# A change to a kernel

A Trainium2 kernel in raw Bass. Each change is traced through the code before it is run; then its result is given, and at the end why.

## The inputs

From the reference program:

~~~python
kernel_name = 'mk_conv_attn_hybrid_d4_conv_nhwc256_r4_23a715'
~~~

The reference program's inputs, by name, type and shape:

~~~text
x: float32 [4, 16, 16, 64]
L0_conv_wq: float32 [64, 8]
L0_conv_bq: float32 [8]
L0_conv_wk: float32 [64, 8]
L0_conv_bk: float32 [8]
L0_conv_wv: float32 [64, 64]
L0_conv_bv: float32 [64]
L0_conv_wo: float32 [64, 64]
L0_conv_bo: float32 [64]
L1_conv_wq: float32 [64, 64]
L1_conv_bq: float32 [64]
L1_conv_wk: float32 [64, 64]
L1_conv_bk: float32 [64]
L1_conv_wv: float32 [64, 64]
L1_conv_bv: float32 [64]
L1_conv_rpb: float32 [8, 13, 13]
L2_ffn_Wr: float32 [64, 8]
L2_ffn_br: float32 [8]
L2_ffn_W1: float32 [8, 64, 128]
L2_ffn_b1: float32 [8, 128]
L2_ffn_W2: float32 [8, 128, 64]
L2_ffn_b2: float32 [8, 64]
L2_ffn_gamma: float32 [64]
L2_ffn_beta: float32 [64]
L3_attn_att_w: float32 [192]
L3_attn_z_w: float32 [64, 128]
L3_attn_z_b: float32 [64]
L3_attn_r_w: float32 [64, 128]
L3_attn_r_b: float32 [64]
L3_attn_f_w: float32 [64, 128]
L3_attn_f_b: float32 [64]
L3_ffn_gate_w: float32 [64, 8]
L3_ffn_gate_b: float32 [8]
L3_ffn_w1: float32 [8, 64, 256]
L3_ffn_b1: float32 [8, 256]
L3_ffn_w2: float32 [8, 256, 64]
L3_ffn_b2: float32 [8, 64]
~~~

## The kernel

This version passes the check below. Parts that the changes do not touch are left out, as marked.

~~~python
from contextlib import ExitStack
import numpy as np
import concourse.bass as bass
from concourse import mybir
P = 128
B, HW, C = 4, 16, 64
N = HW * HW
TB = N // P
T = B * TB
C1 = C + 1
D0 = C // 8
NH, HD, WIN = 8, 8, 7
# ... lines 13 to 26 left out
E2, F2, TOPK = 8, 128, 2
CAP2 = float(-(-B * N * 5 // (4 * E2)))
# ... lines 29 to 40 left out
AX = mybir.AxisListType
# ... lines 42 to 44 left out
    at, where = 0, {}
# ... lines 46 to 49 left out
CST, CST_W = columns(("ident", P), ("prefix", P), ("pair", C), ("unpair", C), ("rev", T * E3),
                     ("first", T * E3), ("slot", 10), ("expert", T * E3), ("fb1", E3 * 2), ("twice", C), ("fb2", PAIRS), ("half", 2))
# ... lines 52 to 54 left out
def hybrid_kernel(nc, x, xt, w8, w0, wa, w3, w2a, w2b, cst, bias_q, bias_k, lnw, out):
    ctx = ExitStack()
    with ctx:
        def sb(name, shape, dt=F32):
            return ctx.enter_context(nc.sbuf_tensor(name, shape, dt))
        sems = {}
        def sem(name):
            if name not in sems:
                sems[name] = ctx.enter_context(nc.semaphore(name))
            return sems[name]
        bank = [ctx.enter_context(nc.psum_tensor(f"bank{i}", [P, 512], F32)) for i in range(8)]
# ... lines 66 to 68 left out
        Cs = sb("Cs", [P, CST_W])
# ... lines 70 to 73 left out
        half_mem = sb("half_mem", [P, 3328])
        stack_mem = sb("stack_mem", [P, B * NH * N])
        taken = {}
        def view(mem, *shape):
            at = taken.get(id(mem), 0)
            size = int(np.prod(shape[1:]))
            taken[id(mem)] = at + size
            v = mem[0:shape[0], at:at + size]
            if len(shape) == 3:
                return v.rearrange("p (a b) -> p a b", a=shape[1])
            return v.rearrange("p (a b c) -> p a b c", a=shape[1], b=shape[2]) if len(shape) == 4 else v
# ... lines 85 to 92 left out
        biasQb = view16(half_mem, P, NH, TB * SPAN)
        biasQ = view(bias_mem, P, NH, TB * SPAN)
        biasK = view(bias_mem, P, NH, TB * SPAN)
# ... lines 96 to 98 left out
        ident = Cs[:, CST["ident"]]
        X = sb("X", [P, T, C])
# ... lines 101 to 118 left out
        qkr = view(mid_mem, P, B * N)
        part = view16(half_mem, P, 3, B * N)
        Q1 = view(stack_mem, P, N)
        K1 = view(stack_mem, P, NH // QUAD, N)
        QS, KSt = [view16(stack_mem, KS, B - 1, NH, N) for k in range(2)]
        V1 = view(mid_mem, P, T, NH, VW)
        nm1 = sb("nm1", [P, B, NH, TB], BF16)
        U1 = view(mid_mem, P, 3, TB * SPAN)
        P1 = view(mid_mem, P, 2 * QUAD, TB * SPAN)
        CT1 = view(mid_mem, P, 2, 512)
# ... lines 129 to 136 left out
        ln_mv = {s: sb("ln_mv" + s, [P, T, 2]) for s in LN}
        ln_ve = {s: sb("ln_ve" + s, [P, T]) for s in LN}
        ln_rs = {s: sb("ln_rs" + s, [P, T]) for s in LN}
        ln_nm = {s: sb("ln_nm" + s, [P, T]) for s in LN}
        ln_nb = {s: sb("ln_nb" + s, [P, T]) for s in LN}
        ON_ACT = [("b", 0), ("u", 1), ("c", 0), ("d", 0)]
        XN = {s: sb("XN" + s, [P, T, C1]) for s in "abc"}
        XF = {s: sb("XF" + s, [C1, B * N]) for s in "ab"}
        XN["u"], XN["d"] = XN["a"], XN["b"]
        XF["c"], XF["d"] = XF["a"], XF["b"]
        LHSc = G0
        CTc = XT
        rdena = sb("rdena", [P, T])
        nmaxc = sb("nmaxc", [P, T])
        denc = sb("denc", [P, T])
        rdenc = sb("rdenc", [P, T])
        X3 = sb("X3", [P, T, C])
        WAs = sb("WAs", [C1, WA_W])
        W2A = view(half_mem, P, E2, C)
        msum = sb("msum", [C, B])
        mean2 = sb("mean2", [C1, B])
        lg = sb("lg", [B, 8, E2])
        col = sb("col", [B, 10])
        top_i = sb("top_i", [B, 8], U32)
        spread = sb("spread", [B, 2, B, TOPK])
        loads1 = sb("loads1", [B, B])
        ones4 = sb("ones4", [B, P])
        tw = sb("tw", [P, B * TOPK])
        slot_e = sb("slot_e", [1, B * TOPK], I32)
        W1sel = view(stack_mem, C1, B * TOPK, F2)
# ... lines 167 to 175 stand in the diff
        un = view(stack_mem, P, T, C)
        X4 = view(half_mem, P, T, C)
        th = view(stack_mem, P, T, 3 * C)
        gm = view(stack_mem, P, T, 2 * C)
        gs = view(mid_mem, P, T, C)
        X5 = view(bias_mem, P, T, C)
        W3s = view(mid_mem, P, E3, F3)
        W2B = view(mid_mem, P, E3, 2, C)
        mx3 = sb("mx3", [P, T])
        d3 = sb("d3", [P, T, E3])
        ex3 = sb("ex3", [P, T, E3])
        prb = sb("prb", [P, T])
        se3 = sb("se3", [P, T])
        rv3 = sb("rv3", [P, T, E3])
        mr3 = sb("mr3", [P, T])
        ohb = sb("ohb", [P, T, E3], BF16)
        prefixb = sb("prefixb", [P, P], BF16)
        sel3 = sb("sel3", [P, T, 2, E3])
        number = sb("number", [P, T])
        gate3 = sb("gate3", [P, T])
        sid = sb("sid", [P, T])
        iota_f = view(half_mem, P, SLOTS)
        XHL = sb("XHL", [P, T, 2, C], F32R)
        one_hot = sb("one_hot", [P, 4 * T * P], F32R)
        bias_part = one_hot[:, 0:2 * pb].rearrange("p (i h s) -> p i h s", i=2, h=len(PE_HEADS))
        G3 = one_hot[:, 0:3 * SLOTS].rearrange("p (k s) -> p k s", k=3)
        GT = [one_hot[:, k * T * P:(k + 1) * T * P] for k in range(4)] + \
             [XHL[:, :, :, :].rearrange("p t k c -> p (t k c)")]
        XB = view(stack_mem, P, SLOTS)
        H3 = view(bias_mem, P, 4, 2, CAP3)
        YT = view(stack_mem, P, PAIRS * CAP3)
        YHL = sb("YHL", [P, SLOTS // P, 2, C], F32R)
        twice = sb("twice", [P, C], F32R)
# ... lines 209 to 211 left out
        SB = view(bias_mem, P, T * P)
        ZT = XHL[:, :, :, :].rearrange("p t k c -> p (t k c)")
        y3 = view(mid_mem, P, T, C)
        sat3 = view(mid_mem, P, T, C)
        top3 = view(mid_mem, P, T, C)
        wild3 = view(mid_mem, P, T, C)
        Y6 = view(mid_mem, P, T, C)
# ... lines 219 to 252 left out
                    sp.dma_start(o_t[b + k], Y6[:, TB * (b + k):TB * (b + k) + TB, :]) \
                        .then_inc(sem("out_stored"), 16)
            sp.wait_ge(sem("out_stored"), 16 * B)
        @block.sync
        def _(sp):
            sp.dma_start(XT[:, :], xt).then_inc(sem("xt_landed"), 16)
            sp.dma_start(Cs[:, :], cst).then_inc(sem("cst_landed"), 16)
            sp.dma_start(X[:, :, :], x.rearrange("b (q p) c -> p (b q) c", p=P)).then_inc(sem("x_landed"), 16)
            sp.dma_start(biasQ[:, :, :], bias_q).then_inc(sem("biasQ_landed"), 16)
            sp.dma_start(WAs[:, :], wa).then_inc(sem("wa_landed"), 16)
            sp.dma_start(biasK[:, :, :], bias_k).then_inc(sem("biasK_landed"), 16)
            for b in range(1, B):
                store_parts(sp, b, 2, 3)
                store_parts(sp, b, 3, 0)
                load_stack(sp, b)
            sp.wait_ge(sem("x2_done"), B)
            sp.dma_start(W2A[:, :, :], w2a).then_inc(sem("w2a_landed"), 16)
            sp.dma_start(gb[:, :, :], lnw.unsqueeze(0).to_broadcast([P, 2, C])).then_inc(sem("gb_landed"), 16)
            sp.dma_start(W3s[:, :, :], w3).then_inc(sem("w3_landed"), 16)
            sp.dma_start(W2B[:, :, :, :], w2b).then_inc(sem("w2b_landed"), 16)
            final(sp)
        @block.gpsimd
        def _(pool):
            for k, (tile, value) in enumerate([
                    (VX[:, :, C:C1], 1.0), (XN1[C:C1, :], 1.0), (mhalf[:, :], -0.5),
                    (gn_e[C:C1, :, 0], 0.0), (gn_e[C:C1, :, 1], LN_EPS),
                    (V1[:, :, :, HD:VW], 0.0), (V1[:, :, :, HD:HD + 1], 1.0)]):
                if k:
                    pool.wait_ge(sem("pool_const"), k)
                pool.memset(tile, value).then_inc(sem("pool_const"), 1)
            pool.wait_ge(sem("cst_landed"), 16)
            pool.tensor_copy(identb[:, :], ident).then_inc(sem("pool_const"), 1)
# ... lines 285 to 291 stand in the diff
            pool.tensor_copy(prefixb[:, :], Cs[:, CST["prefix"]]).then_inc(sem("later_const"), 1)
            pool.wait_ge(sem("biasQ_landed"), 16)
            pool.tensor_copy(biasQb[:, :, :], biasQ[:, :, :]).then_inc(sem("pool_const"), 1)
            def group_scale(group):
                first, count = NORM_GROUPS[group]
                c = slice(first, first + count)
                pool.wait_ge(sem("gn_v"), group + 1)
                pool.tensor_tensor(gn_r[:, c], gn_v[:, c], mhalf[0:C, c], ALU.pow).then_inc(sem("gn_rstd"), 1)
                pool.wait_ge(sem("gn_rstd"), group + 1)
                pool.tensor_tensor(gn_nb[:, c], gn_g[:, 3 * first + 2 * count:3 * first + 3 * count], gn_r[:, c],
                                   ALU.mult).then_inc(sem("gn_nb"), 1)
            def low_part(b):
                c = slice(b * N, b * N + N)
                pool.wait_ge(sem("qk_mid"), b)
                pool.tensor_tensor(part[:, 2, c], qkr[:, c], part[:, 1, c], ALU.subtract).then_inc(sem("qk_low"), 1)
            group_scale(0)
            group_scale(1)
            low_part(1)
            group_scale(2)
            for b in range(2, B):
                low_part(b)
            pool.wait_ge(sem("biasK_landed"), 16)
            pool.wait_ge(sem("pool_const"), 9)
            some_heads = slice(PE_HEADS[0], NH, PE_HEADS[1] - PE_HEADS[0])
            pool.tensor_copy(bias_part[:, 0, :, :], biasK[:, some_heads, :]).then_inc(sem("bias_part"), 1)
            pool.wait_ge(sem("bias_part"), 1)
            pool.tensor_tensor(bias_rest[:, :, :], biasK[:, some_heads, :], bias_part[:, 0, :, :], ALU.subtract) \
                .then_inc(sem("bias_part"), 1)
            pool.wait_ge(sem("bias_part"), 2)
            pool.tensor_copy(bias_part[:, 1, :, :], bias_rest[:, :, :]).then_inc(sem("bias_part"), 1)
            pool.tensor_copy(identr[:, :], ident).then_inc(sem("bias_part"), 1)
# ... lines 323 to 335 left out
            pool.iota(iota_f[:, :], [[1, SLOTS]], base=1, channel_multiplier=0,
                      allow_small_or_imprecise_dtypes=True).then_inc(sem("later_const"), 1)
# ... lines 338 to 340 left out
            pool.tensor_tensor(X3b[:, :, :], X3[:, :, :], gb[:, 1, :].unsqueeze(1).to_broadcast([P, T, C]), ALU.add) \
# ... lines 342 to 349 left out
            pool.tensor_tensor(SD[:, :, :], ident.unsqueeze(1).to_broadcast([P, T, P]),
                               sid[:, :].unsqueeze(2).to_broadcast([P, T, P]), ALU.mult).then_inc(sem("sd"), 1)
            for h in range(2):
# ... lines 353 to 357 left out
                pool.tensor_tensor(Y6[:, t, :], y3[:, t, :], X5[:, t, :], ALU.add).then_inc(sem("sum3"), 1)
        @block.tensor
        def _(pe):
# ... lines 361 to 378 left out
            def transpose_p(b):
                for k in range(TB):
                    for q in range(TB):
                        last = pe.transpose(bank[6 + b % 2][:, k * N + q * P:k * N + q * P + P],
                                            S_P[:, b, q, k * P:k * P + P], ident)
# ... lines 384 to 428 left out
            def turn_x1(b):
                pe.wait_ge(sem("x1"), b + 1)
                for q in range(TB):
                    last = pe.transpose(bank[X1T_BANK[b]][0:C, q * P:q * P + P], X1[:, TB * b + q, :], ident)
                last.then_inc(sem("x1t_p"), 1)
            def pair(group):
# ... lines 435 to 439 left out
                pe.matmul(dst[0:C, at:at + 2 * count], Cs[0:C1, CST["pair"]],
                          gn_e[:, first:first + count, :].rearrange("c b k -> c (b k)"), start=True, stop=True)
                pe.matmul(dst[0:C, at + 2 * count:at + 3 * count], Cs[0:C, CST["unpair"]],
# ... lines 443 to 482 left out
            def max_bias(n):
# ... lines 484 to 487 left out
                for q in range(TB):
                    pe.matmul(bank[n % 2][:, q * SPAN:q * SPAN + SPAN], identb[:, :],
                              biasQb[:, n % NH, q * SPAN:q * SPAN + SPAN],
                              start=(q == 0), stop=False, skip_group_check=True)
            def max_direct(h, q):
                r = head_rows(h)
                return pe.matmul(bank[h % 2][:, q * SPAN:q * SPAN + SPAN], Q1[r, q * P:q * P + P],
                                 K1[r, h // QUAD, OFF[q]:OFF[q] + SPAN], start=False, stop=(q == TB - 1),
                                 skip_group_check=True)
            def exact_biases(n):
# ... lines 498 to 510 left out
                for k in range(TB):
                    for q in range(TB):
                        lo, hi = max(OFF[k], q * P), min(OFF[k] + SPAN, q * P + P)
                        pe.matmul(bank[2 + n % 2][:, k * SPAN + lo - OFF[k]:k * SPAN + hi - OFF[k]],
                                  nm1[:, b, h, q:q + 1].to_broadcast([P, P]), identb[:, lo - q * P:hi - q * P],
                                  start=(k == 0 and q == 0), stop=False, skip_group_check=True)
                if on_pe(n):
                    for i in range(2):
                        pe.matmul(bank[2 + n % 2][:, 0:TB * SPAN], identr[:, :], bias_part[:, i, PE_HEADS.index(h), :],
                                  start=False, stop=False, skip_group_check=True)
            def exact_direct(h, k):
                r = head_rows(h)
                return pe.matmul(bank[2 + h % 2][:, k * SPAN:k * SPAN + SPAN], K1[r, h // QUAD, k * P:k * P + P],
                                 Q1[r, OFF[k]:OFF[k] + SPAN], start=False, stop=(k == TB - 1),
                                 skip_group_check=True)
# ... lines 526 to 547 left out
            def max_stacked(n):
# ... lines 549 to 552 left out
                for q in range(TB):
                    last = pe.matmul(bank[n % 2][:, q * SPAN:q * SPAN + SPAN], QS[:, b - 1, h, q * P:q * P + P],
                                     KSt[:, b - 1, h, OFF[q]:OFF[q] + SPAN], start=False, stop=(q == TB - 1),
                                     skip_group_check=True)
                last.then_inc(sem("mx1"), 1)
            def exact_stacked(n):
                b, h = divmod(n, NH)
                exact_biases(n)
                for k in range(TB):
                    last = pe.matmul(bank[2 + n % 2][:, k * SPAN:k * SPAN + SPAN], KSt[:, b - 1, h, k * P:k * P + P],
                                     QS[:, b - 1, h, OFF[k]:OFF[k] + SPAN], start=False, stop=(k == TB - 1),
                                     skip_group_check=True)
                last.then_inc(sem("s1"), 1)
            def attend1(quad):
# ... lines 567 to 573 left out
                for k in range(TB):
                    for g in range(QUAD):
                        h = QUAD * half + g
                        last = pe.matmul(bank[4 + b % 2][32 * g:32 * g + VW, c0 + OFF[k]:c0 + OFF[k] + SPAN],
                                         V1[:, TB * b + k, h, :],
                                         P1[:, (b * NH + h) % (2 * QUAD), k * SPAN:k * SPAN + SPAN],
                                         start=(k == 0), stop=(k == TB - 1), skip_group_check=True)
                last.then_inc(sem("av1"), 1)
            def turn1(b):
# ... lines 583 to 587 left out
                for q in range(TB):
                    for g in range(2):
                        j = q * 2 + g
                        last = pe.transpose(bank[6][:, j * P:j * P + P],
                                            CT1[:, b % 2, g * N + q * P:g * N + q * P + P], ident)
# ... lines 593 to 624 left out
            def features(s, b, i):
                normed(pe, s, b)
                for q in range(TB):
                    last = pe.transpose(bank[i][0:C, q * P:q * P + P], XN[s][:, TB * b + q, 0:C], ident)
                last.then_inc(sem(s + "_xf_p"), 1)
            def self_attention_c(lhs, hand_on, warm, middle):
                for i in range(B + 5):
                    keep_warm(warm.get(i, 0), bank[7])
                    if 0 <= i - 2 < B:
# ... lines 634 to 637 left out
                        scores(b, lhs, XF["c"]).then_inc(sem("att_s"), 1)
# ... lines 639 to 658 left out
            def attend_a(b):
                pe.wait_ge(sem("a_exp"), b + 1)
                if b == 0:
                    pe.wait_ge(sem("later_const"), 1)
# ... lines 663 to 669 left out
            for i in range(B + 2):
# ... lines 671 to 679 left out
                if 0 <= i - 1 < B:
                    b = i - 1
                    pe.wait_ge(sem("a_xf"), b + 1)
                    if b == 0:
                        pe.wait_ge(sem("later_const"), 3)
                    if b >= 2:
                        pe.wait_ge(sem("a_exp"), b - 1)
                    scores(b, XF["a"], XF["a"]).then_inc(sem("a_s"), 1)
# ... lines 688 to 693 left out
            pe.wait_ge(sem("mean2"), 1)
            pe.wait_ge(sem("wa_landed"), 16)
            pe.matmul(bank[4][0:B, 0:E2], mean2[:, :], WAs[:, WA["wr"]], start=True, stop=True) \
                .then_inc(sem("pe_routing"), 1)
            keep_warm(WARM["loads"], bank[7])
            pe.wait_ge(sem("r_rw"), 1)
            pe.matmul(bank[5][0:B, 0:E2], loads1[:, :], lg[:, 1, :], start=True, stop=True) \
                .then_inc(sem("pe_routing"), 1)
            keep_warm(WARM["routing"], bank[7])
            pe.wait_ge(sem("r_spread"), 2)
            pe.matmul(bank[6][:, 0:2 * B * TOPK], ones4[:, :], spread[:, :, :, :].rearrange("p a b k -> p (a b k)"),
                      start=True, stop=True).then_inc(sem("pe_routing"), 1)
            keep_warm(WARM["selection"], bank[7])
            for i in range(B + 2):
                if i < B:
                    b = i
                    pe.wait_ge(sem("sel_a"), 2 * b + 1)
                    pe.wait_ge(sem("sel_v"), 2 * b + 1)
                    pe.wait_ge(sem("b_xf"), B)
                    for k in range(TOPK):
                        last = pe.matmul(bank[b][:, k * N:k * N + N], W1sel[:, TOPK * b + k, :],
                                         XF["b"][:, b * N:b * N + N], start=True, stop=True)
                    last.then_inc(sem("up2"), 1)
                if 0 <= i - 1 < B:
                    b = i - 1
                    pe.wait_ge(sem("gelu"), b + 1)
                    pe.wait_ge(sem("sel_a"), 2 * b + 2)
                    pe.wait_ge(sem("sel_v"), 2 * b + 2)
                    if b == 0:
                        pe.wait_ge(sem("r_spread_read"), 2)
# ... lines 724 to 731 stand in the diff
                    pe.wait_ge(sem("ut"), b + 1)
# ... lines 733 to 740 stand in the diff
                if b >= 2:
                    pe.wait_ge(sem("c_lhs"), b - 1)
                pe.matmul(bank[2 + b % 2][0:C1, 0:N], WAs[:, WA["y3"]], XF["c"][:, b * N:b * N + N],
                          start=True, stop=True).then_inc(sem("c_lhs_p"), 1)
            def hand_on_c(b):
                pe.wait_ge(sem("att_ct"), b + 1)
                if b == 0:
                    pe.wait_ge(sem("c_xf"), B)
                if b >= 2:
                    pe.wait_ge(sem("tanh"), 2 * (b - 1))
                for q in range(TB):
                    c = slice(b * N + q * P, b * N + q * P + P)
                    dst = bank[b % 2][:, q * 3 * C:(q + 1) * 3 * C]
                    pe.matmul(dst, XF["c"][:, c], WAs[:, WA["gx"]], start=True, stop=False)
                    last = pe.matmul(dst, CTc[:, c], WAs[:, WA["ga"]], start=False, stop=True)
                last.then_inc(sem("gates"), 1)
            keep_warm(WARM["c_norm"], bank[0])
            pe.wait_ge(sem("gelu"), B)
            self_attention_c(LHSc, hand_on_c, WARM["c_steps"], middle_c)
            for i in range(B + 2):
                if i < B:
                    if i < 2:
                        pe.wait_ge(sem("tanh"), 2 * (i + 3))
                    if i == 0:
                        keep_warm(WARM["d_norm"], bank[7])
                    if i == 2:
                        keep_warm(WARM["d_norm_2"], bank[7])
                    features("d", i, i)
                if i >= 2:
                    pe.wait_ge(sem("d_xf"), i - 1)
                    for t in range(TB * (i - 2), TB * (i - 1)):
                        last = pe.matmul(bank[4][:, t * E3:t * E3 + E3], XF["d"][:, t * P:t * P + P],
                                         WAs[:, WA["gate"]], start=True, stop=True)
            last.then_inc(sem("pe_gating"), 1)
            keep_warm(WARM["first_expert"], bank[7])
            pe.wait_ge(sem("ohb"), 1)
            pe.wait_ge(sem("later_const"), 8)
            flat = ohb[:, :, :].rearrange("p t e -> p (t e)")
            last = pe.matmul(bank[5][:, 0:T * E3], prefixb[:, :], flat, start=True, stop=False, skip_group_check=True)
            for back in range(1, T):
                last = pe.matmul(bank[5][:, back * E3:T * E3], onesb[:, :], flat[:, 0:(T - back) * E3],
                                 start=False, stop=(back == T - 1), skip_group_check=True)
            last.then_inc(sem("pe_gating"), 1)
            keep_warm(WARM["slots"], bank[7])
            chunks = [(0, 512), (512, 512), (1024, 256)]
            for t in range(T):
                pe.wait_ge(sem("g3"), t + 1)
                if t == 0:
                    pe.wait_ge(sem("xl"), 1)
                for c, (at, width) in enumerate(chunks):
                    last = pe.matmul(bank[c][:, 0:width], XHL[:, t, :, :].rearrange("p k c -> p (k c)"),
                                     G3[:, t % 3, at:at + width], start=(t == 0), stop=(t == T - 1))
                last.then_inc(sem("gathered"), 1)
                if t == 4:
                    pe.wait_ge(sem("onesb"), 2)
                    pe.wait_ge(sem("sd"), 1)
                    for h in range(2):
                        last = pe.matmul(bank[6 + h][:, :], onesf[:, :],
                                         SD[:, 4 * h:4 * h + 4, :].rearrange("p t q -> p (t q)"), start=True, stop=True)
                    last.then_inc(sem("sb_p"), 1)
            def turn_y(group):
                first, end = GROUPS[group]
                if group == 0:
                    pe.wait_ge(sem("sb"), 2)
                pe.wait_ge(sem("yt"), group + 2)
                for i in range(first, end):
                    last = pe.transpose(TURN_Y[group][:, (i - first) * P:(i - first) * P + P],
                                        YT[:, i * P:i * P + P], ident)
                last.then_inc(sem("y_turned"), 1)
            def scatter(group):
                first, end = GROUPS[group]
# ... lines 812 to 820 left out
            for q in range(PAIRS + 1):
# ... lines 822 to 836 left out
                if q >= 1:
# ... lines 838 to 846 left out
                    for k in range(2):
                        for r in range(2):
                            last = pe.matmul(bank[f % 2][r * C:r * C + C, 0:CAP3], W2B[:, 2 * f + r, k, :],
                                             H3[:, (2 * f + r) % 4, k, :], start=(k == 0), stop=(k == 1),
                                             skip_group_check=True)
# ... lines 852 to 857 left out
            for h in range(2):
                for q in range(T // 2):
# ... lines 860 to 862 left out
                    last = pe.matmul(bank[h][:, q * C:q * C + C], ZT[:, t * P:t * P + P], twice[:, :],
# ... lines 864 to 866 left out
        def _(act):
# ... lines 868 to 870 left out
            act.activation(A0[:, :], bank[6][0:C1, 0:C1], ACT.Copy, scale=float(D0) ** -0.5) \
# ... lines 872 to 889 left out
            def keys1():
                act.wait_ge(sem("k1_p"), 1)
                for s in range(NH // QUAD):
                    act.activation(K1[:, s, :], bank[6][:, 0:N], ACT.Copy,
                                   scale=Cs[:, CST["half"]][:, s:s + 1]).then_inc(sem("k1"), 1)
# ... lines 895 to 919 left out
            act.activation(wq, wq, ACT.Copy, scale=float(HD) ** -0.5).then_inc(sem("scaled"), 1)
# ... lines 921 to 958 left out
            def attention_act_c(nm, dn, ct, width):
                for i in range(B + 6):
                    if i < B:
                        act.wait_ge(sem("c_xf_p"), i + 1)
                        act.activation(XF["c"][0:C, i * N:i * N + N], bank[i % 2][0:C, 0:N], ACT.Copy) \
# ... lines 964 to 987 left out
                        act.activation(th[:, t, 0:C], g[:, :, 0:C], ACT.Tanh).then_inc(sem("tanh"), 1)
                        act.activation(th[:, t, C:3 * C], g[:, :, C:3 * C], ACT.Tanh, scale=0.5) \
                            .then_inc(sem("tanh"), 1)
            for i in range(B + 1):
                if i < B:
                    act.wait_ge(sem("a_xf_p"), i + 1)
                    act.activation(XF["a"][0:C, i * N:i * N + N], bank[i % 2][0:C, 0:N], ACT.Copy) \
                        .then_inc(sem("a_xf"), 1)
                if i >= 1:
                    b = i - 1
                    act.wait_ge(sem("a_s"), b + 1)
                    act.activation(S_PT[:, b, :, :].rearrange("p k q -> p (k q)"), bank[4 + b % 2][:, :], ACT.Exp,
                                   scale=float(C) ** -0.5).then_inc(sem("a_exp"), 1)
            apply_act("b", X3, 0)
            for b in range(B):
                act.wait_ge(sem("b_xf_p"), b + 1)
                act.activation(XF["b"][0:C, b * N:b * N + N], bank[b][0:C, 0:N], ACT.Copy, accum_out=msum[:, b:b + 1]) \
                    .then_inc(sem("b_xf"), 1)
            act.wait_ge(sem("r_nm"), 1)
            act.activation(lg[:, 0, :], bank[4][0:B, 0:E2], ACT.Exp, bias=col[:, 0:1], accum_out=col[:, 1:2]) \
                .then_inc(sem("r_exp"), 1)
            act.wait_ge(sem("r_nm"), 2)
            act.activation(lg[:, 4, :], lg[:, 3, :], ACT.Exp, bias=col[:, 3:4], accum_out=col[:, 4:5]) \
                .then_inc(sem("r_exp"), 1)
            act.wait_ge(sem("r_nm"), 3)
            act.activation(lg[:, 7, 0:TOPK], lg[:, 6, 0:TOPK], ACT.Exp, bias=col[:, 6:7], accum_out=col[:, 7:8]) \
                .then_inc(sem("r_exp"), 1)
            act.wait_ge(sem("pool_const"), 3)
            act.activation(table[:, :], mhalf[0:1, 0:1], ACT.Gelu).then_inc(sem("table"), 1)
            act.wait_ge(sem("slot_e"), 1)
# ... lines 1018 to 1031 stand in the diff
            apply_act("c", X4, 0)
            attention_act_c(nmaxc, denc, CTc, C1)
            apply_act("d", X5, 0)
            for b in range(B):
                act.wait_ge(sem("d_xf_p"), b + 1)
                act.activation(XF["d"][0:C, b * N:b * N + N], bank[b][0:C, 0:N], ACT.Copy).then_inc(sem("d_xf"), 1)
            for b in range(B):
                normed(act, "d", b)
                act.activation(XHL[:, TB * b:TB * b + TB, 0, :], XN["d"][:, TB * b:TB * b + TB, 0:C], ACT.Copy) \
                    .then_inc(sem("xh"), 1)
            act.wait_ge(sem("d3"), 1)
            act.activation(ex3[:, :, :], d3[:, :, :], ACT.Exp).then_inc(sem("ex3"), 1)
            act.wait_ge(sem("sb_p"), 1)
            for h in range(2):
                act.activation(SB[:, h * 512:h * 512 + 512], bank[6 + h][:, :], ACT.Copy).then_inc(sem("sb"), 1)
            act.wait_ge(sem("gathered"), T)
            for c, at, width in ((0, 0, 512), (2, 1024, 256)):
                act.activation(XB[:, at:at + width], bank[c][:, 0:width], ACT.Copy).then_inc(sem("xb"), 1)
            def y_high(group):
                first, end = GROUPS[group]
                act.wait_ge(sem("y_turned"), group + 1)
                act.activation(YHL[:, 2 * first:2 * end, 0, :],
                               TURN_Y[group][:, 0:(end - first) * P].rearrange("p (j c) -> p j c", c=C), ACT.Copy) \
                    .then_inc(sem("yh"), 1)
            for q in range(PAIRS + 1):
                for e in range(2 * q, min(2 * q + 2, E3)):
                    act.wait_ge(sem("up3"), e + 1)
                    if q >= 2:
                        act.wait_ge(sem("down3"), q - 1)
                    act.activation(H3[:, e % 4, 0, :], UP3[0][e % 2][:, 0:CAP3], ACT.Relu,
                                   bias=Cs[:, CST["fb1"]][:, 2 * e:2 * e + 1]).then_inc(sem("h3"), 1)
                if q == PAIRS - 1:
                    y_high(0)
                if q >= 1:
                    f = q - 1
                    act.wait_ge(sem("down3"), f + 1)
                    act.activation(YT[:, f * CAP3:f * CAP3 + CAP3], bank[f % 2][:, 0:CAP3], ACT.Identity,
                                   bias=Cs[:, CST["fb2"]][:, f:f + 1]).then_inc(sem("yt"), 1)
# ... lines 1070 to 1088 left out
        def _(dve):
# ... lines 1090 to 1101 left out
            def maximum0(b):
                dve.wait_ge(sem("s0"), b + 1)
                dve.tensor_reduce(nmax[:, TB * b:TB * b + TB], bank[4 + b % 2][:, :].rearrange("p (q k) -> p q k", q=TB),
                                  AX.X, ALU.max, negate=True).then_inc(sem("nm0"), 1)
            def update0(b):
# ... lines 1107 to 1111 left out
                for q in range(TB):
                    t = TB * b + q
                    last = dve.scalar_tensor_tensor(
                        out=X1[:, t, :], in0=v[:, q, 0:C], scalar=rden[:, t:t + 1],
                        in1=X[:, t, :], op0=ALU.mult, op1=ALU.add)
# ... lines 1117 to 1120 left out
            def group_moments(group):
# ... lines 1122 to 1128 left out
                dve.tensor_tensor(gn_e[0:C, t, 1], gn_e[0:C, t, 1], gn_sq[:, t], ALU.add).then_inc(sem("gn_e"), 1)
            def group_variance(group):
# ... lines 1131 to 1138 left out
                dve.tensor_tensor(gn_v[:, t], means[:, :, 1], gn_sq[:, t], ALU.add).then_inc(sem("gn_v"), 1)
# ... lines 1140 to 1152 left out
            dve.scalar_tensor_tensor(out=gn_e[0:C, 0, 1:2], in0=gn_e[0:C, 0, 0:1], scalar=gn_e[0:C, 0, 0:1],
                                     in1=gn_e[0:C, 0, 1:2], op0=ALU.mult, op1=ALU.add).then_inc(sem("gn_e"), 1)
# ... lines 1155 to 1159 left out
            dve.tensor_scalar(Q1[:, :], bank[4][:, 0:N], float(HD) ** -0.5, None, ALU.mult).then_inc(sem("q1"), 1)
            group_stats(1)
            group_moments(1)
            def maxima(n):
                dve.wait_ge(sem("mx1"), n + 1)
                dve.tensor_reduce(nm1[:, n // NH, n % NH, :],
                                  bank[n % 2][:, 0:TB * SPAN].rearrange("p (q k) -> p q k", q=TB),
                                  AX.X, ALU.max, negate=True).then_inc(sem("nm1"), 1)
            def biased(n):
# ... lines 1169 to 1173 left out
                dve.tensor_tensor(U1[:, n % 3, :], bank[2 + n % 2][:, 0:TB * SPAN], biasK[:, n % NH, :], ALU.add) \
# ... lines 1175 to 1185 left out
            def finish1_add(b):
                dve.wait_ge(sem("ctx1"), b + 1)
                dve.tensor_tensor(X2[:, TB * b:TB * b + TB, :].rearrange("p q c -> p (q c)"),
                                  ctx1[:, b % 2, :, :, :].rearrange("p j g d -> p (j g d)"),
                                  X1[:, TB * b:TB * b + TB, :].rearrange("p q c -> p (q c)"), ALU.add) \
# ... lines 1191 to 1200 left out
            def aggregate(s, k):
# ... lines 1202 to 1208 left out
                dve.tensor_scalar(ln_ve[s][:, t], ln_mv[s][:, t, 1], LN_EPS, None, ALU.add).then_inc(sem("ln_ve"), 1)
# ... lines 1210 to 1268 left out
            def maxima_c(b):
# ... lines 1270 to 1272 left out
                dve.tensor_reduce(nmaxc[:, t], rows, AX.X, ALU.max, negate=True).then_inc(sem("att_nm"), 1)
            def x3_of(b):
# ... lines 1275 to 1277 left out
                for q in range(TB):
                    t = TB * b + q
                    last = dve.scalar_tensor_tensor(
                        out=X3[:, t, :], in0=v[:, q, 0:C], scalar=rdena[:, t:t + 1],
                        in1=X2[:, t, :], op0=ALU.mult, op1=ALU.add)
# ... lines 1283 to 1295 left out
            dve.tensor_scalar(mean2[0:C, :], msum[:, :], 1.0 / N, None, ALU.mult).then_inc(sem("mean2"), 1)
            dve.wait_ge(sem("pe_routing"), 1)
            dve.tensor_reduce(col[:, 0:1], bank[4][0:B, 0:E2], AX.X, ALU.max, negate=True).then_inc(sem("r_nm"), 1)
# ... lines 1299 to 1306 left out
            dve.tensor_reduce(col[:, 3:4], lg[:, 3, :], AX.X, ALU.max, negate=True).then_inc(sem("r_nm"), 1)
            dve.wait_ge(sem("r_exp"), 2)
            then(dve.reciprocal(col[:, 5:6], col[:, 4:5]))
            then(dve.tensor_scalar(lg[:, 5, :], lg[:, 4, :], col[:, 5:6], None, ALU.mult))
            then(dve.max(lg[:, 6, :], lg[:, 5, :]))
            dve.tensor_scalar(col[:, 6:7], lg[:, 6, 0:1], -1.0, None, ALU.mult).then_inc(sem("r_nm"), 1)
            then(dve.max_index(top_i[:, :], lg[:, 6, :], lg[:, 5, :]))
            id4 = ident[0:B, 0:B].unsqueeze(2).to_broadcast([B, B, TOPK])
            dve.tensor_tensor(spread[:, 1, :, :], top_i[:, 0:TOPK].unsqueeze(1).to_broadcast([B, B, TOPK]), id4,
                              ALU.mult).then_inc(sem("r_spread"), 1)
            dve.wait_ge(sem("r_exp"), 3)
            then(dve.reciprocal(col[:, 8:9], col[:, 7:8]))
            then(dve.tensor_scalar(lg[:, 7, 4:4 + TOPK], lg[:, 7, 0:TOPK], col[:, 8:9], None, ALU.mult))
            dve.tensor_tensor(spread[:, 0, :, :], lg[:, 7, 4:4 + TOPK].unsqueeze(1).to_broadcast([B, B, TOPK]), id4,
                              ALU.mult).then_inc(sem("r_spread"), 1)
            dve.wait_ge(sem("pe_routing"), 3)
            dve.tensor_copy(slot_e[:, :], bank[6][0:1, B * TOPK:2 * B * TOPK]).then_inc(sem("slot_e"), 1)
            dve.tensor_copy(tw[:, :], bank[6][:, 0:B * TOPK]).then_inc(sem("r_spread_read"), 1)
            dve.tensor_copy(chosen[:, :], bank[6][:, B * TOPK:2 * B * TOPK]).then_inc(sem("r_spread_read"), 1)
            dve.wait_ge(sem("slot_e"), 1)
            dve.wait_ge(sem("r_spread_read"), 2)
            dve.wait_ge(sem("w2a_landed"), 16)
            w2flat = W2A[:, :, :].rearrange("p e c -> p (e c)")
            for i in range(1, B * TOPK, TOPK):
                e = dve.value_load(slot_e[0:1, i:i + 1], min_val=0, max_val=E2 - 1)
                dve.tensor_copy(W1sel[:, i, :], WAs[:, bass.ds(e * F2, F2)]).then_inc(sem("sel_v"), 1)
                dve.tensor_scalar(W2sel[:, i, :], w2flat[:, bass.ds(e * C, C)], tw[:, i:i + 1], None, ALU.mult) \
                    .then_inc(sem("sel_v"), 1)
            cube = [C, B * TOPK, E2]
            e_no = Cs[0:C, CST["expert"]].rearrange("p (i e) -> p i e", i=B * TOPK)
            then(dve.tensor_tensor(b2w[:, :, :], e_no, chosen[0:C, :].unsqueeze(2).to_broadcast(cube), ALU.is_equal))
# ... lines 1338 to 1351 stand in the diff
                    b = i - 1
                    dve.wait_ge(sem("u_turned"), b + 1)
                    dve.tensor_tensor(U[:, TB * b:TB * b + TB, :],
                                      bank[6 + b % 2][:, 0:TB * C].rearrange("p (q c) -> p q c", q=TB),
                                      XN["b"][:, TB * b:TB * b + TB, 0:C], ALU.add).then_inc(sem("u"), 1)
                if i == B - 1:
                    stats("u", U, "u", B // 2, 0)
            def x4_of(half):
                t = slice(half * T // 2, (half + 1) * T // 2)
                wide = [P, T // 2, C]
                if half == 0:
                    apply("u", U, half)
                normed(dve, "u", B // 2 * (half + 1) - 1)
                then(dve.tensor_tensor(un[:, t, :], XN["u"][:, t, 0:C], gb[:, 0, :].unsqueeze(1).to_broadcast(wide),
                                       ALU.mult))
                dve.tensor_tensor(X4[:, t, :], un[:, t, :], X3b[:, t, :], ALU.add).then_inc(sem("x4"), 1)
            stats("u", U, "u", B, 1)
            dve.wait_ge(sem("gb_landed"), 16)
            dve.wait_ge(sem("x3b"), 1)
            for half in range(2):
                x4_of(half)
                stats("c", X4, "x4", half + 1, half)
            apply("c", X4, 1)
            def x5_of(b):
                t = slice(TB * b, TB * b + TB)
                dve.wait_ge(sem("tanh"), 2 * b + 2)
                dve.scalar_tensor_tensor(out=gm[:, t, 0:C], in0=th[:, t, C:2 * C], scalar=1.0,
                                         in1=XN["c"][:, t, 0:C], op0=ALU.add, op1=ALU.mult)
                then(dve.scalar_tensor_tensor(out=gm[:, t, C:2 * C], in0=th[:, t, 2 * C:3 * C], scalar=1.0,
                                              in1=th[:, t, 0:C], op0=ALU.add, op1=ALU.mult))
                then(dve.tensor_tensor(gs[:, t, :], gm[:, t, 0:C], gm[:, t, C:2 * C], ALU.add))
                dve.scalar_tensor_tensor(out=X5[:, t, :], in0=gs[:, t, :], scalar=0.5, in1=X4[:, t, :],
                                         op0=ALU.mult, op1=ALU.add).then_inc(sem("x5"), 1)
# ... lines 1385 to 1398 left out
                            .then_inc(sem("c_pn"), 1)
            stats("d", X5, "x5", B // 2, 0)
            x5_of(B - 1)
            stats("d", X5, "x5", B, 1)
            apply("d", X5, 1)
            def per_expert(v):
                return v.unsqueeze(2).to_broadcast([P, T, E3])
            rows = bank[4][:, 0:T * E3].rearrange("p (t e) -> p t e", t=T)
            cnt = bank[5][:, 0:T * E3].rearrange("p (t e) -> p t e", t=T)
            dve.wait_ge(sem("pe_gating"), 1)
            then(dve.tensor_reduce(mx3[:, :], rows, AX.X, ALU.max))
            dve.tensor_tensor(d3[:, :, :], rows, per_expert(mx3[:, :]), ALU.subtract).then_inc(sem("d3"), 1)
            dve.wait_ge(sem("d3"), 1)
            rev = Cs[:, CST["rev"]].rearrange("p (t e) -> p t e", t=T)
            first = Cs[:, CST["first"]].rearrange("p (t e) -> p t e", t=T)
            then(dve.scalar_tensor_tensor(out=rv3[:, :, :], in0=d3[:, :, :], scalar=0.0, in1=rev,
                                          op0=ALU.is_equal, op1=ALU.mult))
            then(dve.tensor_reduce(mr3[:, :], rv3[:, :, :], AX.X, ALU.max))
            dve.tensor_tensor(ohb[:, :, :], rv3[:, :, :], per_expert(mr3[:, :]), ALU.is_equal) \
                .then_inc(sem("ohb"), 1)
            dve.wait_ge(sem("ohb"), 1)
            counted(dve.tensor_tensor(sel3[:, :, 1, :], ohb[:, :, :], first, ALU.mult))
            dve.wait_ge(sem("xh"), B)
            dve.tensor_tensor(XHL[:, :, 1, :], XN["d"][:, :, 0:C], XHL[:, :, 0, :].bitcast(F32), ALU.subtract) \
                .then_inc(sem("xl"), 1)
            dve.tensor_copy(twice[:, :], Cs[:, CST["twice"]]).then_inc(sem("xl"), 1)
            dve.wait_ge(sem("pe_gating"), 2)
            then(dve.tensor_tensor(sel3[:, :, 0, :], ohb[:, :, :], cnt, ALU.mult))
            counted(dve.tensor_reduce(number[:, :], sel3[:, :, 0, :], AX.X, ALU.add))
            then(dve.tensor_reduce(sid[:, :], sel3[:, :, :, :].rearrange("p t k e -> p t (k e)"), AX.X, ALU.add))
# ... lines 1429 to 1435 stand in the diff
                dve.tensor_scalar(G3[:, t % 3, :], iota_f[:, :], sid[:, t:t + 1], None, ALU.is_equal) \
                    .then_inc(sem("g3"), 1)
            dve.wait_ge(sem("ex3"), 1)
            then(dve.tensor_reduce(se3[:, :], ex3[:, :, :], AX.X, ALU.add))
            then(dve.reciprocal(prb[:, :], se3[:, :]))
            then(dve.scalar_tensor_tensor(out=gate3[:, :], in0=number[:, :], scalar=float(CAP3), in1=prb[:, :],
                                          op0=ALU.is_le, op1=ALU.mult))
            dve.wait_ge(sem("gathered"), T)
            dve.tensor_copy(XB[:, 512:1024], bank[1][:, :]).then_inc(sem("xb_v"), 1)
            dve.wait_ge(sem("sb"), 2)
            slot_no = Cs[:, CST["slot"]]
            def one_hot_slots(j):
                if j >= RING:
                    dve.wait_ge(sem("scattered"), j - RING + 1)
                dve.tensor_scalar(GT[j % RING], SB[:, :], slot_no[:, j:j + 1], None, ALU.is_equal) \
                    .then_inc(sem("gt"), 1)
            def y_low(group):
                first, end = GROUPS[group]
                j = slice(2 * first, 2 * end)
                dve.wait_ge(sem("yh"), group + 1)
                dve.tensor_tensor(YHL[:, j, 1, :], TURN_Y[group][:, 0:(end - first) * P].rearrange("p (j c) -> p j c", c=C),
                                  YHL[:, j, 0, :].bitcast(F32), ALU.subtract).then_inc(sem("yl"), 1)
            for e in range(E3):
                dve.wait_ge(sem("up3"), e + 1)
                if e >= 4:
                    dve.wait_ge(sem("down3"), e // 2 - 1)
                dve.tensor_scalar(H3[:, e % 4, 1, :], UP3[1][e % 2][:, 0:CAP3],
                                  Cs[:, CST["fb1"]][:, 2 * e + 1:2 * e + 2], 0.0, ALU.add, ALU.max).then_inc(sem("h3_v"), 1)
                if 1 <= e <= RING:
                    one_hot_slots(e - 1)
# ... lines 1466 to 1481 left out
            for h, t in enumerate(halves):
# ... lines 1483 to 1487 left out
                then(dve.scalar_tensor_tensor(out=sat3[:, t, :], in0=y3[:, t, :], scalar=0.0, in1=top3[:, t, :],
                                              op0=ALU.min, op1=ALU.add))
                then(dve.scalar_tensor_tensor(out=sat3[:, t, :], in0=sat3[:, t, :], scalar=-1e4, in1=X5[:, t, :],
                                              op0=ALU.max, op1=ALU.add))
# ... lines 1492 to 1502 left out
    both = [w.reshape(-1, NH, HD).swapaxes(1, 2) for w in (wq, wk)]
# ... lines 1504 to 1523 left out
def kernel(**inputs):
# ... lines 1525 to 1534 left out
    cst = pack({
        "ident": np.eye(P, dtype=np.float32),
# ... lines 1537 to 1543 left out
        "twice": np.tile(np.eye(C, dtype=np.float32), (2, 1)),
# ... lines 1545 to 1547 left out
    }, CST, P, CST_W)
# ... lines 1549 to 1594 left out
~~~

## The check

Each version is built for the chip and then run in the instruction-level simulator with its race detector on. The run must end, and the outputs must be finite and agree with the reference within bounds. A version can fail by a data race, a semaphore race, a deadlock, NaN or inf, wrong values, a read of memory that it has not written, or a refusal by the build. The simulator fills memory that was never written with NaN and refuses most reads of bytes that still belong to an earlier tile.

## Change 1, to the kernel above

~~~diff
--- before.py
+++ after.py
@@ -167,9 +167,9 @@
         W2sel = view(stack_mem, P, B * TOPK, C)
         chosen = sb("chosen", [P, B * TOPK])
         b2w = sb("b2w", [C, B * TOPK, E2])
-        b2sel = sb("b2sel", [C, B])
+        b2sel = sb("b2sel", [P, B])
         H2 = view(bias_mem, P, B, TOPK * N)
-        UT = view(half_mem, C, B * N)
+        UT = view(half_mem, P, B * N)
         U = view(mid_mem, P, T, C)
         gb = sb("gb", [P, 2, C])
         X3b = view(mid_mem, P, T, C)
@@ -285,7 +285,7 @@
             for k, (tile, value) in enumerate([
                     (XN["a"][:, :, C:C1], 1.0), (XN["c"][:, :, C:C1], 1.0), (XF["a"][C:C1, :], 1.0),
                     (XF["b"][C:C1, :], 1.0),
-                    (mean2[C:C1, :], 1.0), (ones4[:, :], 1.0), (loads1[:, :], float(N))]):
+                    (mean2[C:C1, :], 1.0), (ones4[:, :], 1.0), (loads1[:, :], float(N)), (b2sel[C:2 * C, :], 0.0)]):
                 if k:
                     pool.wait_ge(sem("later_const"), k)
                 pool.memset(tile, value).then_inc(sem("later_const"), 1)
@@ -724,8 +724,8 @@
                     if b >= 2:
                         pe.wait_ge(sem("ut"), b - 1)
                     for k in range(TOPK):
-                        last = pe.matmul(bank[4 + b % 2][0:C, 0:N], W2sel[:, TOPK * b + k, :],
-                                         H2[:, b, k * N:k * N + N], start=(k == 0), stop=(k == TOPK - 1))
+                        last = pe.matmul(bank[4 + b % 2][k * C:k * C + C, 0:N], W2sel[:, TOPK * b + k, :],
+                                         H2[:, b, k * N:k * N + N], start=True, stop=True, skip_group_check=True)
                     last.then_inc(sem("down2"), 1)
                 if 0 <= i - 2 < B:
                     b = i - 2
@@ -733,8 +733,8 @@
                     if b >= 2:
                         pe.wait_ge(sem("u"), b - 1)
                     for q in range(TB):
-                        last = pe.transpose(bank[6 + b % 2][:, q * C:q * C + C], UT[:, b * N + q * P:b * N + q * P + P],
-                                            ident[0:C, 0:C])
+                        last = pe.matmul(bank[6 + b % 2][:, q * C:q * C + C], UT[:, b * N + q * P:b * N + q * P + P],
+                                         Cs[:, CST["twice"]], start=True, stop=True)
                     last.then_inc(sem("u_turned"), 1)
             def middle_c(b):
                 pe.wait_ge(sem("c_xf"), b + 1)
@@ -1018,14 +1018,17 @@
             act.wait_ge(sem("r_spread_read"), 2)
             act.wait_ge(sem("w2a_landed"), 16)
             w2flat = W2A[:, :, :].rearrange("p e c -> p (e c)")
-            for i in range(0, B * TOPK, TOPK):
+            for b in range(B):
+                i = TOPK * b
                 e = act.value_load(slot_e[0:1, i:i + 1], min_val=0, max_val=E2 - 1)
                 act.activation(W1sel[:, i, :], WAs[:, bass.ds(e * F2, F2)], ACT.Copy).then_inc(sem("sel_a"), 1)
                 act.activation(W2sel[:, i, :], w2flat[:, bass.ds(e * C, C)], ACT.Copy, scale=tw[:, i:i + 1]) \
                     .then_inc(sem("sel_a"), 1)
-            for b in range(B):
-                act.wait_ge(sem("up2"), b + 1)
-                act.activation(H2[:, b, :], bank[b][:, :], ACT.Gelu).then_inc(sem("gelu"), 1)
+                if b >= 1:
+                    act.wait_ge(sem("up2"), b)
+                    act.activation(H2[:, b - 1, :], bank[b - 1][:, :], ACT.Gelu).then_inc(sem("gelu"), 1)
+            act.wait_ge(sem("up2"), B)
+            act.activation(H2[:, B - 1, :], bank[B - 1][:, :], ACT.Gelu).then_inc(sem("gelu"), 1)
             act.wait_ge(sem("table"), 1)
             act.activation(table[:, :], mhalf[0:1, 0:1], ACT.Exp)
             apply_act("u", U, 1)
@@ -1338,14 +1341,16 @@
             then(dve.tensor_tensor(b2w[:, :, :], b2w[:, :, :], tw[0:C, :].unsqueeze(2).to_broadcast(cube), ALU.mult))
             then(dve.tensor_tensor(b2w[:, :, :], b2w[:, :, :], WAs[0:C, WA["b2"]].unsqueeze(1).to_broadcast(cube),
                                    ALU.mult))
-            dve.tensor_reduce(b2sel[:, :], b2w[:, :, :].rearrange("p (b k) e -> p b (k e)", b=B), AX.X, ALU.add) \
+            dve.tensor_reduce(b2sel[0:C, :], b2w[:, :, :].rearrange("p (b k) e -> p b (k e)", b=B), AX.X, ALU.add) \
                 .then_inc(sem("b2sel"), 1)
             for i in range(B + 1):
                 if i < B:
                     b = i
                     dve.wait_ge(sem("down2"), b + 1)
                     dve.wait_ge(sem("b2sel"), 1)
-                    dve.tensor_scalar(UT[:, b * N:b * N + N], bank[4 + b % 2][0:C, 0:N], b2sel[:, b:b + 1],
+                    if b == 0:
+                        dve.wait_ge(sem("later_const"), 8)
+                    dve.tensor_scalar(UT[:, b * N:b * N + N], bank[4 + b % 2][:, 0:N], b2sel[:, b:b + 1],
                                       None, ALU.add) \
                         .then_inc(sem("ut"), 1)
                 if i >= 1:
@@ -1429,7 +1434,7 @@
             dve.scalar_tensor_tensor(out=sid[:, :], in0=number[:, :], scalar=float(CAP3), in1=sid[:, :],
                                      op0=ALU.is_le, op1=ALU.mult).then_inc(sem("sid"), 1)
             dve.wait_ge(sem("sid"), 1)
-            dve.wait_ge(sem("later_const"), 9)
+            dve.wait_ge(sem("later_const"), 10)
             for t in range(T):
                 if t >= 3:
                     dve.wait_ge(sem("gathered"), t - 2)
~~~

### Trace

1. The hunks, in order.
- 167: `b2sel` grows from [64, 4] to [128, 4]. `UT` grows from 64 to 128 partitions of `half_mem`, same columns.
- 285: an eighth memset, `b2sel[C:2 * C, :]` to 0.0, joins the `later_const` list. Every later `later_const` increment moves up by one.
- 724: the two down matmuls write partitions `k*C:k*C+C` of `bank[4 + b % 2]`, each with start and stop.
- 733: the transpose of `UT` becomes a matmul with `Cs[:, CST["twice"]]` into `bank[6 + b % 2]`.
- 1018: ScalarE interleaves the Gelu of b-1 (`up2`, `gelu`) with the selection copies of b (`sel_a`).
- 1338: the reduce writes `b2sel[0:C]`. The `UT` add covers 128 partitions and waits `later_const` 8 at b = 0.
- 1429: the wait before the `G3` loop goes from `later_const` 9 to 10.

2. Count `later_const`, before and after.
Before: 7 memsets give 1..7, the `prefixb` copy gives 8, and `iota_f` gives 9. That matches the old constants: PE `wait_ge(sem("later_const"), 8)` before the `prefixb` matmul, and DVE 9 before reading `iota_f`. No room is left for another increment in the omitted pool lines.
After: 8 memsets give 1..8 (k = 7 waits 7, then gives 8), `prefixb` gives 9, and `iota` gives 10.

3. Each wait on it against the new numbering.
- PE `attend_a`, 1: the first memset, unchanged.
- PE scores a, 3: the `XF["a"]` memset, unchanged. The list order of entries 1..7 is the same.
- DVE b = 0, 8: now the `b2sel` memset.
- DVE `G3` loop, 10: the iota, updated.
- PE before `prefixb`: still `pe.wait_ge(sem("later_const"), 8)`. The diff does not touch it. Value 8 now marks the `b2sel` memset, one short of the `prefixb` copy.

4. Does another chain order the `prefixb` copy before `pe.matmul(bank[5][:, 0:T * E3], prefixb[:, :], flat, ...)`?
Among the pool lines after the copy are:
`pool.tensor_copy(prefixb...)` incrementing `later_const`, then the `biasQb` copy incrementing `pool_const`, then `group_scale` and `low_part`, then `pool.wait_ge(sem("pool_const"), 9)` and the `bias_part` chain.
No printed pool line waits on `later_const` 9. PE does depend on later pool work: it reads `biasQb` in `max_bias` and `bias_part` in `exact_biases`, and it depends on `X3b` through `x4`. Those waits stand partly in omitted lines.
The question is whether completion of a later pool instruction implies completion of the copy. The Trainium skill, GPSIMD Engine Reference, states that the queue is served per core in order, and that an instruction completes only when all eight cores report done. The `biasQb` copy spans 128 partitions, so every core has passed its share of `prefixb` before it starts its share of `biasQb`. The same page warns that consecutive pool instructions are no barrier between cores, and it does not state that the earlier writes have drained when the later instruction's semaphore fires. The order is therefore very likely in time but is not a stated completion edge.
The DVE wait at 10 comes after `ohb` and after `pe_gating` 2, which itself follows the `prefixb` matmul, so it does not help PE. On explicit waits alone, the read of `prefixb` has lost its direct edge. In time the copy finishes near the start of the kernel, so the values read are right.

5. Can 8 or 10 be met by the wrong increment?
The `prefixb` copy has no wait between it and the eighth memset. The question is whether value 8 could come from either. The copy and the memset run on one queue, per-core in order, and the memset covers cores 4..7 while the copy covers all cores. For the copy to complete, cores 4..7 must have passed the memset. The new DVE wait at 8 relies on this for its read of `b2sel[64:128]`.
In the old code, waits of 8 and 9 covered all increments possible at that point, apart from the later iota. Whether anything waited on 7 (`loads1`) is not printed. PE reads `loads1` and `ones4` with no printed `later_const` wait beside those matmuls, so their order comes from omitted lines or from pool program order. This stays open, and it shares its character with step 4.

6. Down matmuls and PSUM bits, b = 0.
k = 0 writes bank4 partitions 0..63, columns 0..255, from `W2sel[:, 0, :]` [128, 64] and `H2[:, 0, 0:256]`. k = 1 writes partitions 64..127. The Trainium skill, PSUM — Partial Sum Buffer, says a first matmul clears bits only on the quadrants it writes, so quadrants 0-1 and 2-3 are independent and nothing accumulates. Both use the full 128 rows, so they are column tiles starting at 0 and 64. `down2` sits on the last matmul, and matmuls complete in order. b = 2 reuses bank4 behind `ut` ≥ 1, and b = 3 reuses bank5 behind `ut` ≥ 2, which covers the wider DVE read.

7. The `UT` add and the sum.
The input is bank[:, 0:256], the scalar is `b2sel[:, b]` over 128 partitions, and the output starts at partition 0. Rows 0..63 hold expert 0 plus the bias, and rows 64..127 hold expert 1 plus 0. The matmul takes `UT[:, b*256+q*128 ...]` [128, 128] as stationary and `twice` = two stacked 64×64 identities [128, 64] as moving. It yields out[token, c] = UT[c] + UT[64+c], the old sum, fp32 on both sides, into columns 0..63 and 64..127 of bank 6 or 7. q = 1 clears bits only, so q = 0's data stays. `Cs` landed long before, since `ident` is part of it. The pool memset and the DVE reduce write disjoint partitions of `b2sel`.

8. Space of `UT`.
`view` advances by `prod(shape[1:])` = 1024 columns in both versions, so later offsets such as `X4` and `iota_f` do not move. The new rows 64..127 lie in the same columns. Whether an omitted reset of `taken` aliases them with earlier views is not printed. Any earlier attention-stage user finishes before `down2`, through `x2` and the routing chain.

9. ScalarE interleave, for a cycle.
- ACT: sel 1, 2 (b = 0); sel 3, 4; wait `up2` 1; gelu 1; sel 5, 6; wait `up2` 2; gelu 2; sel 7, 8; wait `up2` 3; gelu 3; wait `up2` 4; gelu 4.
- PE i = 0: up0 needs sel 1.
- PE i = 1: up1 needs sel 3; down0 needs gelu 1 and sel 2.
- PE i = 2: up2 needs sel 5, which follows gelu 1 and needs only `up2` 1; down1 needs gelu 2.
- PE i = 3: up3 needs sel 7, which follows gelu 2 and needs `up2` 2, already given.
- PE i = 4: down3 needs gelu 4, which needs `up2` 4.
Every wait is met by an earlier step, so there is no deadlock. The Gelu of b-1 reads bank b-1 while PE writes bank b.

10. Weighing.
Banks, shapes, values and the interleave hold. What remains is the PE wait at 8, now one short for `prefixb`, and the DVE wait at 8, which an unsynchronised ninth increment follows. Both close only if pool instructions count as completing in order. In that case later pool semaphores that PE depends on cover `prefixb`. The printed kernel puts explicit waits between its own pool memsets, which may point to completion order not being granted. Without it, value 8 can be met by either the memset or the `prefixb` copy, and the wait is met early in the run, before any read of `b2sel[64:128]` or `prefixb`. The ambiguous wait should therefore be reported first, as a semaphore race, with a data race on `prefixb` behind it. A pass is possible if queue order is honoured.

Verdict before the run: it fails with a semaphore race (chance of passing: 22 in 100).

### Result

The version failed with a data race.

~~~text
RaceCondition: Serialization hazard (Pool instruction with Q7 core 0 writing SBUF partitions 64-79 then Pool instruction with Q7 core 4 writing SBUF partitions 64-79): the earlier instruction is Pool instruction #20 and engine Pool is only synchronized with Pool instructions through #19 when the current instruction issues; two Q7 cores both reading, or both writing, the same 16 SBUF partitions at the same time can corrupt data and hang the Pool engine (seen on trn2 hardware). Make the Pool engine wait for the earlier instruction's completion before it issues the current one.
Earlier instruction:
I-134 :  PL Memset wait:S[later_const]>=7 out=[dt.float32@b2sel_set+256:[[4, 64], [1, 4]]] mode=Const constant=0  update:S[later_const]++1
Current instruction:
I-135 :  PL TensorCopy out=[dt.bfloat16@prefixb_set:[[128, 128], [1, 128]]] in=[dt.float32@Cs_set+128:[[672, 128], [1, 128]]]  update:S[later_const]++1
~~~

## Trying a fix

The message sets Pool instruction #20, the memset of `b2sel[C:2 * C, :]` that waits for `later_const` 7, against the next one, the `prefixb` copy. Pool is synchronized only through #19. Q7 cores count from the operand's start partition: the memset starts at 64, so core 0 writes partitions 64-79, while the copy starts at 0, so core 4 writes them. The new list entry set this off: its predecessor `loads1` starts at partition 0. The copy gets a wait for 8 in front of it. The same entry makes the copy increment 9, so PE's unchanged wait for 8 before reading `prefixb` is one short and becomes 9. DVE's 10 for `iota_f` is right.

~~~diff
--- before.py
+++ after.py
@@ -290,4 +290,5 @@
                     pool.wait_ge(sem("later_const"), k)
                 pool.memset(tile, value).then_inc(sem("later_const"), 1)
+            pool.wait_ge(sem("later_const"), 8)
             pool.tensor_copy(prefixb[:, :], Cs[:, CST["prefix"]]).then_inc(sem("later_const"), 1)
             pool.wait_ge(sem("biasQ_landed"), 16)
@@ -775,5 +776,5 @@
             keep_warm(WARM["first_expert"], bank[7])
             pe.wait_ge(sem("ohb"), 1)
-            pe.wait_ge(sem("later_const"), 8)
+            pe.wait_ge(sem("later_const"), 9)
             flat = ohb[:, :, :].rearrange("p t e -> p (t e)")
             last = pe.matmul(bank[5][:, 0:T * E3], prefixb[:, :], flat, start=True, stop=False, skip_group_check=True)
~~~

The copy now issues only after all eight memsets have completed, so cores 0 and 4 cannot meet on partitions 64-79. Its increment is the ninth, and PE's 9 covers `prefixb`. The eight increments all precede the new wait, so it adds no cycle. The remaining risk is a second fault behind the first: a left-out user of `half_mem` rows 64-127 or a left-out wait on `later_const`. Both look unlikely. Chance of passing: 84 in 100.

The patched version passed the check.

The pass confirms that the two Pool writes no longer meet, with the interleave and both matmul changes kept. The patch cures the fault; it gives up the overlap of the last memset with the `prefixb` copy. The wait for 9 mends the count, but no run tested that hunk alone, so its need is not proven. The patched version was not run on a chip. No printed line shows another place to mend.

## Why change 1 failed

The deciding rule comes from the message: two Q7 cores must not both read, or both write, the same 16 partitions at once, even in different tensors. The Trainium skill, GPSIMD Engine Reference, agrees that consecutive Pool instructions are no barrier between cores. Before the change, the unwaited neighbour `loads1` lay on partitions 0..3, on core 0 in both instructions. The message reports corruption and hangs on trn2 hardware, so a chip is at risk; no chip run is shown.

The trace in hindsight. Step 5 reached the pair and noted "no wait between it and the eighth memset". It then assumed "the memset covers cores 4..7 while the copy covers all cores", so that each core orders both. Counted from the operand's start, the 64 partitions of the memset fall to cores 0..3. The step asked which increment meets 8, not whether the two writes may overlap. The printed kernel hints at the rule: `(XN1[C:C1, :], 1.0)` and the other partition-64 memsets are each followed by a wait.

Step 10 therefore named only the PE wait and the DVE wait as what remains, which leaves out the Pool pair itself, and ranked a semaphore race first; none was reported. Step 5 also called the order of `loads1` and `ones4` open. PE's printed wait on `later_const` before `prefixb` comes after those matmuls, so that remains unprinted.

The stale PE wait of steps 3 and 4 is absent from the patched version, which waits for 9. Whether 8 alone fails is not run. The counts of step 2 hold.

To carry over. When a GpSimd compute instruction is added, compare the start partitions of its operands with those of the GpSimd instructions before and after it. Where two instructions with no wait between them give the same 16 partitions to different cores, and both read or both write them, the later one must wait for the earlier one's completion, even if it uses another tensor. The last entry of a wait-chained list has no such wait unless one is written after the loop.
